# Reworked two-wait helper `hold` in the GNN and MoE kernel, with its use between the batch-norm statistics steps

A Trainium2 kernel in raw Bass, reviewed for correctness before it was run.

## The reference

~~~python
import numpy as np
import jax
import jax.numpy as jnp
def _softmax(x, axis=-1):
    return jax.nn.softmax(x, axis=axis)
def _gelu(x):
    return jax.nn.gelu(x, approximate=True)
def _silu(x):
    return jax.nn.silu(x)
def _sigmoid(x):
    return jax.nn.sigmoid(x)
def _layernorm(x, axis=-1, eps=1e-05):
    m = jnp.mean(x, axis=axis, keepdims=True)
    v = jnp.var(x, axis=axis, keepdims=True)
    return (x - m) / jnp.sqrt(v + eps)
def _scatter_add(tgt, idx, src, axis=0):
    return tgt.at[idx].add(src)
def _segment_sum(src, seg, n):
    return jax.ops.segment_sum(src, seg, n)
kernel_name = 'mk_gnn_ffn_d1_gnn_r8_071fa7'
def setup_inputs(seed: int=0):
    np.random.seed(seed)
    _w = jnp.asarray
    def _rec_inputs():
        import jax
        import jax.numpy as jnp
        _gk = jax.random.key(seed)
        x = -0.0003713 + 1 * jax.random.normal(jax.random.fold_in(_gk, 1), (6250, 256), jnp.float32)
        src = jax.random.randint(jax.random.fold_in(_gk, 2), (100000,), 0, 6250, jnp.int32)
        dst = jnp.minimum((6250 * jax.random.uniform(jax.random.fold_in(_gk, 3), (100000,)) ** 2.0).astype(jnp.int32), 49999)
        _o = jnp.argsort(dst, stable=True)
        src = src[_o]
        dst = dst[_o]
        edge_attr_96 = -4.21973e-05 + 0.999841 * jax.random.normal(jax.random.fold_in(_gk, 12), (100000, 96), jnp.float32)
        return (x, src, dst, edge_attr_96)
    x, src, dst, edge_attr_96 = _rec_inputs()
    def _L0_gnn_setup():
        import jax, jax.numpy as jnp
        import numpy as np
        N_NODES = 6250
        N_EDGES = 100000
        EDGE_F = 96
        NODE_F = 256
        GLOB_F = 64
        HIDDEN = 1024
        N_GRAPHS = 8
        MLP_IN = NODE_F + 3 * EDGE_F + GLOB_F
        key = jax.random.key(seed)
        ks = jax.random.split(key, 9)
        x = jax.random.normal(ks[0], (N_NODES, NODE_F), dtype=jnp.float32)
        edge_attr = jax.random.normal(ks[1], (N_EDGES, EDGE_F), dtype=jnp.float32)
        u = jax.random.normal(ks[2], (N_GRAPHS, GLOB_F), dtype=jnp.float32)
        W1 = jax.random.normal(ks[3], (MLP_IN, HIDDEN), dtype=jnp.float32) * (1.0 / np.sqrt(MLP_IN))
        b1 = jax.random.normal(ks[4], (HIDDEN,), dtype=jnp.float32) * 0.01
        W2 = jax.random.normal(ks[5], (HIDDEN, NODE_F), dtype=jnp.float32) * (1.0 / np.sqrt(HIDDEN))
        b2 = jax.random.normal(ks[6], (NODE_F,), dtype=jnp.float32) * 0.01
        edge_index = jax.random.randint(ks[7], (2, N_EDGES), 0, N_NODES, dtype=jnp.int64 if jax.config.jax_enable_x64 else jnp.int32)
        batch = jnp.sort(jax.random.randint(ks[8], (N_NODES,), 0, N_GRAPHS, dtype=jnp.int32))
        return {'x': x, 'edge_attr': edge_attr, 'u': u, 'W1': W1, 'b1': b1, 'W2': W2, 'b2': b2, 'edge_index': edge_index, 'batch': batch}
    _L0_gnn_all = _L0_gnn_setup()
    _L0_gnn_in = {k: v for k, v in _L0_gnn_all.items() if k in ('u', 'W1', 'b1', 'W2', 'b2')}
    del _L0_gnn_all
    def _L0_ffn_setup():
        import jax, jax.numpy as jnp
        import numpy as np
        B, S, H, F, E, K = (8, 512, 256, 512, 16, 2)
        EPS = 1e-05
        key = jax.random.key(seed)
        ks = jax.random.split(key, 9)
        sc = 0.02
        return {'x': jax.random.normal(ks[0], (B, S, H), dtype=jnp.float32), 'gate_w': jax.random.normal(ks[1], (H, E), dtype=jnp.float32) * sc, 'gate_b': jnp.zeros((E,), dtype=jnp.float32), 'w1': jax.random.normal(ks[2], (E, H, F), dtype=jnp.float32) * sc, 'b1': jnp.zeros((E, F), dtype=jnp.float32), 'w2': jax.random.normal(ks[3], (E, F, H), dtype=jnp.float32) * sc, 'b2': jnp.zeros((E, H), dtype=jnp.float32), 'gamma': jnp.ones((H,), dtype=jnp.float32), 'beta': jnp.zeros((H,), dtype=jnp.float32)}
    _L0_ffn_all = _L0_ffn_setup()
    _L0_ffn_in = {k: v for k, v in _L0_ffn_all.items() if k in ('gate_w', 'gate_b', 'w1', 'b1', 'w2', 'b2', 'gamma', 'beta')}
    del _L0_ffn_all
    return {'x': x, 'src': src, 'dst': dst, 'edge_attr_96': edge_attr_96, 'L0_gnn_u': _L0_gnn_in['u'], 'L0_gnn_W1': _L0_gnn_in['W1'], 'L0_gnn_b1': _L0_gnn_in['b1'], 'L0_gnn_W2': _L0_gnn_in['W2'], 'L0_gnn_b2': _L0_gnn_in['b2'], 'L0_ffn_gate_w': _L0_ffn_in['gate_w'], 'L0_ffn_gate_b': _L0_ffn_in['gate_b'], 'L0_ffn_w1': _L0_ffn_in['w1'], 'L0_ffn_b1': _L0_ffn_in['b1'], 'L0_ffn_w2': _L0_ffn_in['w2'], 'L0_ffn_b2': _L0_ffn_in['b2'], 'L0_ffn_gamma': _L0_ffn_in['gamma'], 'L0_ffn_beta': _L0_ffn_in['beta']}
def reference(x, src, dst, edge_attr_96, L0_gnn_u, L0_gnn_W1, L0_gnn_b1, L0_gnn_W2, L0_gnn_b2, L0_ffn_gate_w, L0_ffn_gate_b, L0_ffn_w1, L0_ffn_b1, L0_ffn_w2, L0_ffn_b2, L0_ffn_gamma, L0_ffn_beta):
    import jax
    import jax.numpy as jnp
    def _L0_gnn_ref(x, edge_attr, u, W1, b1, W2, b2, edge_index, batch):
        import jax, jax.numpy as jnp
        import numpy as np
        N_NODES = 6250
        N_EDGES = 100000
        EDGE_F = 96
        NODE_F = 256
        GLOB_F = 64
        HIDDEN = 1024
        N_GRAPHS = 8
        MLP_IN = NODE_F + 3 * EDGE_F + GLOB_F
        col = edge_index[1]
        n = x.shape[0]
        out1 = jax.ops.segment_sum(edge_attr, col, num_segments=n)
        cnt = jax.ops.segment_sum(jnp.ones((edge_attr.shape[0], 1), edge_attr.dtype), col, num_segments=n)
        out2 = jax.ops.segment_max(edge_attr, col, num_segments=n)
        out2 = jnp.where(cnt > 0, out2, jnp.zeros_like(out2))
        out3 = out1 / jnp.maximum(cnt, 1.0)
        h = jnp.concatenate([x, out1, out2, out3, u[batch]], axis=1)
        h = jax.nn.relu(h @ W1 + b1) @ W2 + b2
        return h + x
    def _L0_ffn_ref(x, gate_w, gate_b, w1, b1, w2, b2, gamma, beta):
        import jax, jax.numpy as jnp
        import numpy as np
        B, S, H, F, E, K = (8, 512, 256, 512, 16, 2)
        EPS = 1e-05
        gate_logits = x @ gate_w + gate_b
        topk_vals, topk_idx = jax.lax.top_k(gate_logits, K)
        topk_w = jax.nn.softmax(topk_vals, axis=-1)
        h = jax.nn.relu(jnp.einsum('bsh,ehf->bsef', x, w1) + b1)
        expert_out = jnp.einsum('bsef,efh->bseh', h, w2) + b2
        sel = jnp.take_along_axis(expert_out, topk_idx[:, :, :, None], axis=2)
        moe = jnp.sum(topk_w[..., None] * sel, axis=2)
        y = x + moe
        mu = jnp.mean(y, axis=-1, keepdims=True)
        var = jnp.var(y, axis=-1, keepdims=True)
        return (y - mu) / jnp.sqrt(var + EPS) * gamma + beta
    edge_index = jnp.stack([src, dst])
    batch0 = jnp.zeros((6250,), jnp.int32)
    x = x + _L0_gnn_ref(_layernorm(x, axis=-1), edge_attr_96, L0_gnn_u, L0_gnn_W1, L0_gnn_b1, L0_gnn_W2, L0_gnn_b2, edge_index, batch0)
    x = x + _L0_ffn_ref(_layernorm(x, axis=-1)[None], L0_ffn_gate_w, L0_ffn_gate_b, L0_ffn_w1, L0_ffn_b1, L0_ffn_w2, L0_ffn_b2, L0_ffn_gamma, L0_ffn_beta)[0]
    return x
_drawn_inputs = setup_inputs
def setup_inputs(seed=0):
    import zlib
    import numpy as np
    out = dict(_drawn_inputs(seed))
    spreads = {'L0_ffn_gate_b': (0.0, 0.384),
     'L0_ffn_b1': (0.0, 0.8),
     'L0_ffn_b2': (0.0, 0.367),
     'L0_ffn_gamma': (1.0, 0.2),
     'L0_ffn_beta': (0.0, 0.274)}
    factors = {'L0_gnn_b1': 8.0, 'L0_gnn_b2': 8.0, 'L0_ffn_w1': 3.094}
    for name, (base, spread) in spreads.items():
        noise = np.random.default_rng([zlib.crc32(name.encode()), seed]).standard_normal(out[name].shape)
        drawn = base * np.exp(spread * noise) if base else spread * noise
        out[name] = jnp.asarray(drawn.astype(out[name].dtype))
    for name, factor in factors.items():
        out[name] = (out[name] * factor).astype(out[name].dtype)
    return out
~~~

## The kernel before

This version failed with a semaphore race:

~~~text
SemaphoreRace: Activation (I-5064) waits for semaphore $131 xa_got0 >= 1, which can be met part-way through Activation (I-1116) (incremented it to 16): on hardware the wait may pass before all of it has landed.
~~~

Parts that the change does not touch are left out, as marked.

~~~python
from contextlib import ExitStack
import concourse.bass as bass
from concourse import mybir
ALU = mybir.AluOpType
ACT = mybir.ActivationFunctionType
AX_X = mybir.AxisListType.X
F32 = mybir.dt.float32
I32 = mybir.dt.int32
U32 = mybir.dt.uint32
P = 128
FMAX = 3.4028234663852886e38
EPS = 1e-5
ROUND = 12582912.0
class Area:
    def __init__(self, mem, lo, hi):
        self.mem, self.at, self.hi = mem, lo, hi
    def take(self, *shape, parts=P, dt=F32):
        n = 1
        for s in shape:
            n *= s
        assert self.at + n <= self.hi, (self.at, n, self.hi)
        ap = self.mem[0:parts, self.at:self.at + n]
        self.at += n + n % 2
        if dt is not F32:
            ap = ap.bitcast(dt)
        if len(shape) > 1:
            names = [f"d{i}" for i in range(len(shape))]
            sizes = {k: v for k, v in zip(names[1:], shape[1:])}
            ap = ap.rearrange(f"p ({' '.join(names)}) -> p {' '.join(names)}", **sizes)
        return ap
class Steps:
    def __init__(self, eng, sem, base=0):
        self.eng, self.sem, self.base, self.n = eng, sem, base, 0
    def mark(self, ins):
        ins.then_inc(self.sem, 1)
        self.n += 1
        return self.n
    def wait(self, n=None, alone=False):
        (hold if alone else type(self.eng).wait_ge)(*((self.eng, self.sem, self.base + (self.n if n is None else n))))
def in_pairs(eng, n, body, ahead=0):
    pairs = (n - ahead) // 2
    with eng.Fori(0, pairs) as g:
        body(g * 2, g, 0)
        body(g * 2 + 1, g, 1)
    for i in range(2 * pairs, n):
        body(i, i // 2, i % 2)
def hold(eng, sem, value):
    eng.wait_ge(sem, 1)
    eng.wait_ge(sem, value)
def after(i, g, b, n=1):
    return i + n, g + (b + n) // 2, (b + n) % 2
def gnn_moe_kernel(nc, x, dst, edge_attr, u, gW1, gb1, gW2, gb2, gate_w, gate_b,
                   ew1, eb1, ew2, eb2, gamma, beta, out):
    N, D = x.shape
    E, EF = edge_attr.shape
    GF = u.shape[1]
    HID = gW1.shape[1]
    NX, _, FF = ew1.shape
    NT = 125
    TILES = N // NT
    MACROS = TILES // 2
    M = 2 * NT
    DC, HC, FC = D // P, HID // P, FF // P
    T = 80
    PIECES = E // T
    CHUNKS = -(-PIECES // P)
    FULL = CHUNKS - 1
    LASTP = PIECES - FULL * P
    LEVEL = 2
    LEVELS = CHUNKS // LEVEL
    ROWS = 250
    ROWE = E // ROWS
    SB = 5
    SLOT_TILES = (2 * N - NX) // P + NX
    EW = DC * FF + FC * D
    OB = 5
    EJ = NX * TILES
    HID_U = D + 3 * EF
    LINKS = [(lo, min(lo + 512, CHUNKS * P)) for lo in range(0, CHUNKS * P, 512)]
    assert TILES * NT == N and PIECES * T == E and ROWS * ROWE == E and TILES % SB == 0
    s_sum = nc.dram_tensor("run_sum", [E, EF], F32).ap()
    s_max = nc.dram_tensor("run_max", [E, EF], F32).ap()
    carry = nc.dram_tensor("piece_carry", [PIECES, 2 * EF], F32).ap()
    xln_d = nc.dram_tensor("x_normed", [N, D], F32).ap()
    gnn_d = nc.dram_tensor("gnn_out", [N, D], F32).ap()
    x2_d = nc.dram_tensor("x2_normed", [N, D], F32).ap()
    x1b_d = nc.dram_tensor("x1_plus_beta", [N, D], F32).ap()
    ys_d = nc.dram_tensor("expert_rows", [SLOT_TILES * P, D], F32).ap()
# ... lines 89 to 97 left out
    with ExitStack() as ctx:
        def sem(name):
            return ctx.enter_context(nc.semaphore(name))
        TOTAL = 53200
        KEPT = 5600
        mem = ctx.enter_context(nc.sbuf_tensor("mem", [P, TOTAL], F32))
# ... lines 104 to 126 left out
        IX = k.take(TILES, 2, parts=NT, dt=U32)
        rowU = k.take(TILES, parts=NT, dt=U32)
        row_now = [k.take(1, parts=NT, dt=U32) for _ in range(SB)]
        MV = k.take(TILES, 2, parts=NT)
        rstd, nmr, sdv = (k.take(TILES, parts=NT) for _ in range(3))
        stat = [k.take(6, parts=NT) for _ in range(4)]
        gatef = k.take(MACROS, parts=1)
        gatei = k.take(MACROS, parts=1, dt=I32)
# ... lines 135 to 139 left out
        mvt = [k.take(2, parts=NT) for _ in range(2)]
        mvt2 = [k.take(2, 2, parts=NT) for _ in range(2)]
        WN = [k.take(NX, parts=NT) for _ in range(2)]
        sd2 = [k.take(1, parts=NT) for _ in range(2)]
# ... lines 144 to 159 left out
        EARLY = (LN2 - X2_END) // EW
# ... lines 161 to 166 left out
        WORK = a.at
        XN = [a.take(2, D, parts=NT) for _ in range(2)]
        GM = [a.take(2, EF, parts=NT) for _ in range(2)]
        GS = [a.take(2, EF, parts=NT) for _ in range(2)]
        GC = [a.take(2, 2 * EF, parts=NT) for _ in range(2)]
        IXn = [a.take(2, 2, parts=NT, dt=U32) for _ in range(2)]
        CS = [a.take(2, EF, parts=NT) for _ in range(2)]
        diff, take_c, take_p = (a.take(2, EF, parts=NT) for _ in range(3))
        RAW = [a.take(2, 2, EF, parts=NT) for _ in range(2)]
        NB = [a.take(2, 3, EF, parts=NT) for _ in range(2)]
        XT = [a.take(DC, M) for _ in range(2)]
        AT = [a.take(3, M, parts=EF) for _ in range(2)]
        H = a.take(HC, M)
        GO = [a.take(2, D, parts=NT) for _ in range(2)]
        WORK_END = a.at
# ... lines 182 to 184 left out
        L = a.take(CHUNKS * P, parts=64)
        CT = [a.take(3, P, parts=64) for _ in range(2)]
        CR = [a.take(2, EF) for _ in range(2)]
# ... lines 188 to 193 left out
        SR = [a.take(ROWE, parts=NT, dt=I32) for _ in range(SB)]
        XS = [a.take(2, D, parts=NT) for _ in range(2)]
        XA = [a.take(2, D, parts=NT) for _ in range(2)]
        XO = [a.take(2, D, parts=NT) for _ in range(2)]
# ... lines 198 to 209 left out
        OL = [a.take(OB, P, parts=NT) for _ in range(2)]
        OH = [a.take(OB, SLOT_TILES, parts=NT) for _ in range(2)]
# ... lines 212 to 215 left out
        XG = [a.take(D) for _ in range(2)]
# ... lines 217 to 219 left out
        YO = [a.take(D) for _ in range(2)]
        ER = [a.take(2, D, parts=NT) for _ in range(2)]
        EX = [a.take(D, parts=NT) for _ in range(2)]
        EB = [a.take(D, parts=NT) for _ in range(2)]
# ... lines 224 to 227 left out
        WT = [a.take(P, parts=NX) for _ in range(2)]
        ps = ctx.enter_context(nc.psum_tensor("ps", [P, 8 * 512], F32))
        def bank(n, lo=0, hi=512, parts=P):
            return ps[0:parts, n * 512 + lo:n * 512 + hi]
        ld_dst, ld_par, consts, consts_step = sem("ld_dst"), sem("ld_par"), sem("consts_ready"), sem("consts_step")
        dve_setup, dve_search, dve_counts = sem("dve_setup"), sem("firsts_counted"), sem("rows_counted")
        bc_firsts, bc_tails, heads_f, tails_f = sem("firsts_spread"), sem("tails_spread"), sem("firsts_float"), sem("tails_float")
# ... lines 235 to 238 left out
        xs_got = [sem(f"xs_got{i}") for i in range(2)]
        x_seen, stats_step, var_ready, sd_ready, rstd_ready = sem("x_seen"), sem("stats_step"), sem("var_ready"), sem("sd_ready"), sem("rstd_ready")
        xa_got = [sem(f"xa_got{i}") for i in range(2)]
        xo_ready = sem("xo_ready")
# ... lines 243 to 255 left out
        h_psum, h_ready, g_psum, g_out = sem("h_psum"), sem("h_ready"), sem("g_psum"), sem("g_out")
        go_stored = [sem(f"gnn_rows_stored{i}") for i in range(2)]
        ln_got = [sem(f"norm2_rows_got{i}") for i in range(2)]
        ln_read, ln_step, x1b_ready = sem("norm2_rows_read"), sem("norm2_step"), sem("x1b_ready")
        x1b_stored = [sem(f"x1b_stored{i}") for i in range(2)]
        x1_all, sd2_ready, n2_step = sem("x1_all"), sem("norm2_sd_ready"), sem("norm2_rstd_step")
        x2_st = [sem(f"x2_rows_stored{i}") for i in range(2)]
        x2_rows, x2_stored, x2_turned, x2_out, logits = sem("x2_rows"), sem("x2_stored"), sem("x2_turned"), sem("x2_turned_out"), sem("logits")
        route, prefix_in, prefix_out, gap_ready, e_gap, slots_in = sem("route_step"), sem("prefix_in"), sem("prefix_out"), sem("gap_ready"), sem("e_gap"), sem("hi_lo_ready")
        ol_ready, oh_ready, hot_used = sem("lo_hot_ready"), sem("hi_hot_ready"), sem("one_hots_used")
        slots_psum, slots_ready, pos_ready, texp_ready, w_loaded = sem("slots_psum"), sem("slots_ready"), sem("pos_ready"), sem("tile_experts_ready"), sem("expert_weights_loaded")
        slot_copied = sem("slot_copied")
        xg_got = [sem(f"slot_rows_got{i}") for i in range(2)]
        xt_psum, xt_ready, h1_psum, h1_ready = sem("xt_psum"), sem("xt_ready"), sem("h1_psum"), sem("h1_ready")
        h2_psum, h2_ready, y_psum, y_ready = sem("h2_psum"), sem("h2_ready"), sem("y_psum"), sem("y_ready")
        yo_stored = [sem(f"expert_rows_stored{i}") for i in range(2)]
        ys_all = sem("expert_rows_all")
        pos_copied, er_read = sem("pos_copied"), sem("combine_rows_read")
        er_got = [sem(f"combine_rows_got{i}") for i in range(2)]
        ex_got = [sem(f"combine_x_got{i}") for i in range(2)]
        ws_now, wt_psum, wt_ready, bias_psum, bias_read = sem("ws_now"), sem("wt_psum"), sem("wt_ready"), sem("bias_psum"), sem("bias_read")
        c_step, c_var, c_sd, c_nm, c_norm, c_last, c_out = (sem(f"combine_{n}") for n in ("step", "var", "sd", "shift", "norm", "last", "out"))
        out_stored = [sem(f"out_stored{i}") for i in range(2)]
        dve_free = sem("dve_done_with_route")
        def row(ap, parts):
            return ap.rearrange("(o n) -> o n", o=1).to_broadcast([parts, ap.shape[0]])
        def spread(ap, axis, n):
            shape = list(ap.shape)
            shape.insert(axis, n)
            return ap.unsqueeze(axis).to_broadcast(shape)
        block = ctx.enter_context(nc.Block())
        @block.sync
        def _(sp):
            sp.dma_start(Dst[:, 0:FULL, :], dst_rows[0:FULL * P, :].rearrange("(s p) t -> p s t", p=P)).then_inc(ld_dst, 16)
            sp.dma_start(Dst[0:LASTP, FULL, :], dst_rows[FULL * P:PIECES, :]).then_inc(ld_dst, 16)
            sp.dma_start(rowI, dst2[:, 0:1].rearrange("r o -> o r"), allow_slow_non_contiguous=True).then_inc(ld_dst, 16)
            sp.dma_start(tailI, dst_rows[:, T - 1:T].rearrange("r o -> o r"), allow_slow_non_contiguous=True).then_inc(ld_dst, 16)
            def load_x(i, g, b):
                sp.wait_ge(x_seen, i + 1)
                sp.dma_start(XS[b], by_macro(x)[bass.ds(i, 1)]).then_inc(xs_got[b], 16)
            in_pairs(sp, MACROS, load_x)
            sp.dma_start(Eb[0][:], edges_q[0:P]).then_inc(e_got[0], 16)
            sp.dma_start(Eb[1][:], edges_q[P:2 * P]).then_inc(e_got[1], 16)
            def edge_chunk(s, g, b):
                parts = LASTP if isinstance(s, int) and s == FULL else P
                sp.wait_ge(sum_scanned, s + 1)
                sp.dma_start(sum_q[bass.ds(s * P, parts)], Sb[0:parts]).then_inc(st_sum, 16)
                sp.wait_ge(max_scanned, s + 1)
                sp.dma_start(max_q[bass.ds(s * P, parts)], Eb[b][0:parts]).then_inc(st_max[b], 16)
# ... lines 305 to 310 left out
                if not isinstance(s, int) or s + 2 < CHUNKS:
                    more = LASTP if isinstance(s, int) and s + 2 == FULL else P
                    sp.dma_start(Eb[b][0:more], edges_q[bass.ds((s + 2) * P, more)]).then_inc(e_got[b], 16)
            in_pairs(sp, CHUNKS, edge_chunk, ahead=4)
# ... lines 315 to 366 left out
        def _(pool):
# ... lines 368 to 374 left out
            st.mark(pool.memset(epsc, EPS))
            st.mark(pool.iota(numbers, pattern=[[1, P]], base=0, channel_multiplier=0,
                              allow_small_or_imprecise_dtypes=True))
            st.mark(pool.iota(node, pattern=[[NT, TILES]], base=0, channel_multiplier=1,
                              allow_small_or_imprecise_dtypes=True))
            st.wait()
            pool.affine_select(out=ident, in_=ident, compare_op=ALU.not_equal, fill=1.0, base=0,
                               pattern=[[-1, P]], channel_multiplier=1)
            pool.affine_select(out=upper, in_=upper, compare_op=ALU.is_gt, fill=0.0, base=0,
                               pattern=[[1, NT]], channel_multiplier=-1)
            pool.affine_select(out=shift, in_=shift, compare_op=ALU.not_equal, fill=1.0, base=1,
                               pattern=[[-1, NT]], channel_multiplier=1)
            pool.affine_select(out=corner, in_=corner, compare_op=ALU.not_equal, fill=1.0, base=-(NT - 1),
                               pattern=[[-1000, NT]], channel_multiplier=1).then_inc(consts, 1)
            pool.wait_ge(rows_ready, 1)
            with pool.Fori(0, TILES // SB) as g:
                for b in range(SB):
                    hold(pool, row_read, g * SB + b + 1)
                    pool.tensor_copy(row_now[b], rowU[:, bass.ds(g * SB + b, 1)]).then_inc(row_copied, 1)
                    hold(pool, row_copied, g * SB + b + 1)
                    pool.indirect_dma_start(out=SR[b], out_offset=None, in_=dst2,
                                            in_offset=bass.IndirectOffsetOnAxis(row_now[b], 0)).then_inc(row_got[b], 16)
            pool.wait_ge(index_ready, 1)
            pool.wait_ge(setup_done, 2)
            def gather(i, g, b):
                level = pool.value_load(gatei[0:1, bass.ds(i, 1)], min_val=1, max_val=LEVELS)
                hold(pool, chunk_done, level * LEVEL)
                pool.wait_ge(turned, i + 1)
                pool.tensor_copy(IXn[b], IX[:, bass.ds(2 * i, 2), :]).then_inc(ix_copied, 1)
                hold(pool, ix_copied, i + 1)
                for lv in range(1, LEVELS + 1):
                    edges, pieces = min(E, lv * LEVEL * P * T), min(PIECES, lv * LEVEL * P)
                    with pool.If(level == lv):
                        for a in range(2):
                            last, before = (bass.IndirectOffsetOnAxis(IXn[b][:, a, n:n + 1], 0) for n in range(2))
                            pool.indirect_dma_start(out=GM[b][:, a, :], out_offset=None, in_=s_max[0:edges], in_offset=last).then_inc(gathered[b], 16)
                            pool.indirect_dma_start(out=GS[b][:, a, :], out_offset=None, in_=s_sum[0:edges], in_offset=last).then_inc(gathered[b], 16)
                            pool.indirect_dma_start(out=GC[b][:, a, :], out_offset=None, in_=carry[0:pieces], in_offset=before).then_inc(gathered[b], 16)
                pool.dma_start(XN[b], by_macro(xln_d)[bass.ds(i, 1)]).then_inc(gathered[b], 16)
            def join(i, g, b):
# ... lines 415 to 432 left out
            def slot_rows(i, g, b):
                hold(pool, xt_psum, i + 1)
                pool.tensor_copy(slot_now[b], slotU[:, bass.ds(i, 1)]).then_inc(slot_copied, 1)
                hold(pool, slot_copied, i + 1)
                pool.indirect_dma_start(out=XG[b], out_offset=None, in_=x2_d,
                                        in_offset=bass.IndirectOffsetOnAxis(slot_now[b], 0)).then_inc(xg_got[b], 16)
            in_pairs(pool, SLOT_TILES, slot_rows)
            pool.wait_ge(ys_all, 1)
            def expert_rows(i, g, b):
                hold(pool, er_read, i + 1)
                pool.tensor_copy(pos_now[b], posU[:, :, bass.ds(i, 1)].rearrange("p k o -> p (k o)")).then_inc(pos_copied, 1)
                hold(pool, pos_copied, i + 1)
                for kk in range(2):
                    pool.indirect_dma_start(out=ER[b][:, kk, :], out_offset=None, in_=ys_d,
# ... lines 447 to 449 left out
        def _(act):
            def param(dst_ap, src, slow=False):
                act.dma_start(dst_ap, src, allow_slow_non_contiguous=slow).then_inc(ld_par, 16)
            param(W1u, gW1[HID_U:HID_U + GF, :])
# ... lines 454 to 565 left out
        def _(pe):
            for sm, n in ((turned, 2), (turned_out, 1), (h_ready, 2), (g_psum, 2), (g_out, 1), (logits, 2), (x2_out, 2),
                          (hot_used, 2), (x2_turned, 2), (xt_psum, 2), (xt_ready, 2), (h1_ready, 2), (h2_ready, 2), (y_psum, 2), (y_ready, 2),
                          (bias_read, 2), (wt_psum, 2)):
                pe.sem_inc(sm, n)
            pe.wait_ge(consts, 1)
            pe.wait_ge(heads_f, 1)
            pe.matmul(bank(0, 0, ROWS, NT), ones[0:1, 0:NT], rowF, start=True, stop=True).then_inc(bc_firsts, 1)
# ... lines 574 to 581 left out
            pe.wait_ge(ends_ready, 1)
            pe.matmul(bank(5, 0, TILES, NT), shift, endn, start=True, stop=False)
            pe.matmul(bank(5, 1, TILES, NT), corner, endn[:, 0:TILES - 1], start=False, stop=True).then_inc(starts_psum, 1)
            pe.wait_ge(index_ready, 1)
            pe.wait_ge(cbias_ready, 1)
# ... lines 587 to 595 left out
            def layer1(i, g, b):
                pe.wait_ge(turned_out, i + 2)
                for hc in range(HC):
                    pe.wait_ge(h_ready, i * HC + hc + 1)
                    h = bank(3 + hc % 2, 0, M)
                    for c in range(DC):
                        pe.matmul(h, W1x[:, c, hc * P:(hc + 1) * P], XT[b][:, c, :], start=(c == 0), stop=False)
                    for s in range(3):
                        ins = pe.matmul(h, W1a[:, s, hc * P:(hc + 1) * P], AT[b][:, s, :], start=False, stop=(s == 2))
                    ins.then_inc(h_psum, 1)
            def layer2(i, g, b):
# ... lines 607 to 644 left out
            slots = bank(0, 0, SLOT_TILES)
            pe.matmul(slots, zeros[0:NT, 0:P], ones[0:NT, 0:SLOT_TILES], start=True, stop=False)
            for kk in range(2):
                def place(n, g, b, kk=kk):
                    pe.wait_ge(oh_ready, n + 1 + kk * (TILES // OB))
                    for m in range(OB):
                        ins = pe.matmul(slots, OL[b][:, m, :], OH[b][:, m, :], start=False, stop=False)
                    ins.then_inc(hot_used, 1)
                in_pairs(pe, TILES // OB, place)
            pe.matmul(slots, zeros[0:NT, 0:P], ones[0:NT, 0:SLOT_TILES], start=False, stop=True).then_inc(slots_psum, 1)
            pe.wait_ge(slots_ready, 1)
            pe.wait_ge(texp_ready, 1)
# ... lines 657 to 707 left out
        def _(dve):
# ... lines 709 to 713 left out
            st = Steps(dve, dve_setup)
            def op(ins, then=None):
                st.mark(ins)
                st.wait()
            st.mark(dve.memset(Lrow, 0.0))
            dve.wait_ge(ld_dst, 4 * 16)
            dve.tensor_copy(rowF, rowI).then_inc(heads_f, 1)
            st.mark(dve.tensor_copy(tailF, tailI))
            st.wait()
            dve.tensor_tensor(Lrow[:, 1:PIECES], tailF[:, 1:PIECES], tailF[:, 0:PIECES - 1], ALU.is_equal).then_inc(tails_f, 1)
            dve.wait_ge(consts, 1)
            dve.wait_ge(bc_firsts, 1)
            dve.sem_inc(dve_search, 1)
            with dve.Fori(0, TILES) as j:
                dve.wait_ge(dve_search, j + 1)
                dve.scalar_tensor_tensor(out=junk[:, 0:ROWS], in0=bank(0, 0, ROWS, NT), scalar=node[:, bass.ds(j, 1)],
                                         in1=ones[0:NT, 0:ROWS], op0=ALU.is_le, op1=ALU.mult,
                                         accum_out=firsts[:, bass.ds(j, 1)]).then_inc(dve_search, 1)
            dve.wait_ge(dve_search, TILES + 1)
            op(dve.tensor_scalar(firsts, firsts, 1.0, 0.0, ALU.subtract, ALU.max))
            dve.tensor_copy(rowU, firsts).then_inc(rows_ready, 1)
            def stats(i, g, b):
                s1 = Steps(dve, stats_step, i * 5)
                dve.wait_ge(xs_got[b], (g + 1) * 16)
                for a in range(2):
                    s1.mark(dve.bn_stats(stat[2 * b + a], XS[b][:, a, :]))
                s1.wait()
                for a in range(2):
                    ins = dve.bn_aggr(mvt2[b][:, a, :], stat[2 * b + a])
                    s1.mark(ins)
                s1.wait()
                s1.mark(dve.tensor_copy(MV[:, bass.ds(2 * i, 2), :], mvt2[b]))
                dve.sem_inc(x_seen, 1)
                assert s1.n == 5
            in_pairs(dve, MACROS, stats)
            dve.wait_ge(stats_step, MACROS * 5)
            dve.sem_inc(var_ready, 1)
            with dve.Fori(0, TILES // SB) as g:
                for b in range(SB):
                    dve.wait_ge(row_got[b], (g + 1) * 16)
                    dve.wait_ge(row_read, g * SB + b + SB)
                    dve.scalar_tensor_tensor(out=junk, in0=SR[b], scalar=node[:, bass.ds(g * SB + b, 1)],
                                             in1=ones[0:NT], op0=ALU.is_le, op1=ALU.mult,
                                             accum_out=inrow[:, bass.ds(g * SB + b, 1)]).then_inc(row_read, 1)
            dve.wait_ge(row_read, TILES + SB)
            dve.scalar_tensor_tensor(out=endn, in0=firsts, scalar=float(ROWE), in1=inrow, op0=ALU.mult, op1=ALU.add).then_inc(ends_ready, 1)
            dve.wait_ge(sd_ready, 1)
            op(dve.reciprocal(rstd, sdv))
            op(dve.scalar_tensor_tensor(out=nmr, in0=MV[:, :, 0], scalar=-1.0, in1=rstd, op0=ALU.mult, op1=ALU.mult))
            dve.sem_inc(rstd_ready, 1)
            dve.wait_ge(starts_psum, 1)
            op(dve.tensor_copy(startn, bank(5, 0, TILES, NT)))
            op(dve.tensor_tensor(tA, endn, startn, ALU.subtract))
            op(dve.tensor_scalar(has, tA, 1.0, None, ALU.min))
            op(dve.tensor_scalar(tA, tA, 1.0, None, ALU.max))
            op(dve.reciprocal(tB, tA))
            op(dve.tensor_tensor(rch, tB, has, ALU.mult))
            op(dve.tensor_scalar(tA, endn, 1.0, 0.0, ALU.subtract, ALU.max))
            op(dve.tensor_copy(IX[:, :, 0], tA))
            op(dve.tensor_scalar(tB, tA, 1.0 / T, -0.5 + 0.5 / T, ALU.mult, ALU.add))
            op(dve.tensor_scalar(tB, tB, ROUND, None, ALU.add))
            op(dve.tensor_scalar(tB, tB, ROUND, None, ALU.subtract))
            op(dve.tensor_scalar(tA, tB, 1.0, 0.0, ALU.subtract, ALU.max))
            op(dve.tensor_copy(IX[:, :, 1], tA))
            op(dve.tensor_scalar(tB, tB, float(T), None, ALU.mult))
            op(dve.tensor_tensor(cp, startn, tB, ALU.is_lt))
            op(dve.tensor_scalar(cb, cp, 1.0, FMAX, ALU.subtract, ALU.mult))
            op(dve.memset(gatef, float(LEVELS)))
            op(dve.tensor_scalar(gatef[:, 0:MACROS - 1], startn[0:1, 2:TILES:2], 1.0, 0.0, ALU.subtract, ALU.max))
            op(dve.tensor_scalar(gatef[:, 0:MACROS - 1], gatef[:, 0:MACROS - 1], 1.0 / (T * P * LEVEL), 0.5 + 0.5 / (T * P * LEVEL), ALU.mult, ALU.add))
            op(dve.tensor_scalar(gatef, gatef, ROUND, None, ALU.add))
            op(dve.tensor_scalar(gatef, gatef, ROUND, None, ALU.subtract))
            op(dve.tensor_copy(gatei, gatef))
            dve.sem_inc(index_ready, 1)
# ... lines 788 to 790 left out
            for n, (lo, hi) in enumerate(LINKS):
                st.mark(dve.tensor_copy(L[:, lo:hi], bank(1 + n, 0, hi - lo, 64)))
            st.wait()
            dve.sem_inc(setup_done, 1)
            op(dve.tensor_scalar(L[32:64], L[32:64], 2.0, -1.0, ALU.mult, ALU.add))
            op(dve.tensor_scalar(L[32:64], L[32:64], FMAX, None, ALU.mult))
            op(dve.memset(Kk, 1.0))
            op(dve.tensor_tensor(Kk[:, 0:FULL, 1:T], Dst[:, 0:FULL, 1:T], Dst[:, 0:FULL, 0:T - 1], ALU.is_equal))
            op(dve.tensor_tensor(Kk[0:LASTP, FULL, 1:T], Dst[0:LASTP, FULL, 1:T], Dst[0:LASTP, FULL, 0:T - 1], ALU.is_equal))
            op(dve.tensor_scalar(Kx, Kk, 2.0, -1.0, ALU.mult, ALU.add))
            op(dve.tensor_scalar(Kx, Kx, FMAX, None, ALU.mult))
            op(dve.memset(CT[1][0:32], 0.0))
            op(dve.memset(CT[1][32:64], -FMAX))
            def edges(s, g, b):
                parts = LASTP if isinstance(s, int) and s == FULL else P
                now = bass.ds(s, 1)
                dve.wait_ge(e_got[b], (g + 1) * 16)
# ... lines 808 to 819 left out
                for n, rows in enumerate((Sb, Eb[b])):
                    for q in range(4):
                        s1.mark(dve.transpose(CT[b][32 * n:32 * n + 32, :, 32 * q:32 * q + 32],
                                              rows[32 * q:32 * q + 32, T - 1, :].rearrange("p (b c) -> p b c", b=3)))
                s1.wait()
                for n, (mask, o0, o1) in enumerate(((L[0:32], ALU.mult, ALU.add), (L[32:64], ALU.min, ALU.max))):
                    for r in range(3):
                        s1.mark(dve.tensor_tensor_scan(out=CT[b][32 * n:32 * n + 32, r, :], data0=mask[:, bass.ds(s * P, P)], data1=CT[b][32 * n:32 * n + 32, r, :],
                                                       initial=CT[1 - b][32 * n:32 * n + 32, r, P - 1:P], op0=o0, op1=o1))
                s1.wait()
                for n in range(2):
                    for q in range(4):
                        s1.mark(dve.transpose(CR[b][32 * q:32 * q + 32, n, :].rearrange("p (b c) -> p b c", b=3),
                                              CT[b][32 * n:32 * n + 32, :, 32 * q:32 * q + 32]))
                s1.wait()
                assert s1.n == 22
                dve.sem_inc(carry_ready, 1)
            in_pairs(dve, CHUNKS, edges, ahead=2)
            def norm2(i, g, b):
                s1 = Steps(dve, ln_step, i * 9)
                two = bass.ds(2 * i, 2)
                dve.wait_ge(ln_got[b], (g + 1) * 48)
                dve.wait_ge(x1b_stored[b], (g + 1) * 16)
                s1.mark(dve.tensor_tensor(Lg[b], Lg[b], b2bc, ALU.add))
                s1.wait()
                s1.mark(dve.tensor_tensor(Lg[b], Lg[b], Ln[b], ALU.add))
                s1.wait()
                s1.mark(dve.tensor_tensor(Lg[b], Lg[b], Lx[b], ALU.add))
                s1.wait()
                s1.mark(dve.tensor_copy(X2[:, two, :], Lg[b]))
                for a in range(2):
                    s1.mark(dve.bn_stats(stat[2 * b + a], Lg[b][:, a, :]))
                dve.tensor_tensor(Lb[b], Lg[b], betabc, ALU.add).then_inc(x1b_ready, 1)
                dve.wait_ge(x1b_ready, i + 1)
                s1.wait()
                dve.sem_inc(ln_read, 1)
                for a in range(2):
                    s1.mark(dve.bn_aggr(mvt2[b][:, a, :], stat[2 * b + a]))
                s1.wait()
                s1.mark(dve.tensor_copy(MV[:, two, :], mvt2[b]))
                assert s1.n == 9
            dve.wait_ge(chunk_done, CHUNKS)
            in_pairs(dve, MACROS, norm2)
            dve.wait_ge(ln_step, MACROS * 9)
            dve.sem_inc(x1_all, 1)
            dve.wait_ge(sd2_ready, 1)
            op(dve.reciprocal(rstd, sdv))
            def norm2_rows(i, g, b):
                dve.wait_ge(x2_turned, i + 1)
                dve.wait_ge(x2_st[b], (g + 1) * 16)
                for a in range(2):
                    j = bass.ds(2 * i + a, 1)
                    ins = dve.tensor_scalar(X2now[b][:, a, :], X2[:, j, :], MV[:, j, 0], rstd[:, j], ALU.subtract, ALU.mult)
                ins.then_inc(x2_rows, 1)
            in_pairs(dve, MACROS, norm2_rows)
            def each_tile(v):
                return spread(v, 1, TILES)
            def each_expert(v):
                return spread(v, 2, NX)
# ... lines 879 to 881 left out
            st.mark(dve.memset(keepm, 1.0))
            st.wait()
            op(dve.memset(keepm[:, :, 0:1], 0.0))
            dve.wait_ge(logits, MACROS + 2)
# ... lines 886 to 903 left out
            op(dve.tensor_scalar(eN, incl[:, :, TILES - 1], 1.0 / P, 0.5 - 0.5 / P, ALU.mult, ALU.add))
            op(dve.tensor_scalar(eN, eN, ROUND, None, ALU.add))
            op(dve.tensor_scalar(eN, eN, ROUND, None, ALU.subtract))
            op(dve.tensor_tensor_scan(out=eI, data0=ones[0:NT, 0:NX], data1=eN, initial=0.0, op0=ALU.mult, op1=ALU.add))
            op(dve.tensor_tensor(eE, eI, eN, ALU.subtract))
            op(dve.tensor_scalar(eE, eE, float(P), None, ALU.mult))
            op(dve.tensor_tensor(tcmp, spread(eI[0:1], 1, SLOT_TILES), spread(numbers[0:1, 0:SLOT_TILES], 2, NX), ALU.is_le))
            op(dve.tensor_reduce(tsum, tcmp, AX_X, ALU.add))
            op(dve.tensor_scalar(tsum, tsum, float(NX - 1), None, ALU.min))
            dve.tensor_copy(texp, tsum).then_inc(texp_ready, 1)
            op(dve.tensor_tensor(incl, incl, tot, ALU.subtract))
# ... lines 915 to 923 left out
            op(dve.tensor_scalar(hiq, loq, 1.0 / P, -0.5 + 0.5 / P, ALU.mult, ALU.add))
            op(dve.tensor_scalar(hiq, hiq, ROUND, None, ALU.add))
            op(dve.tensor_scalar(hiq, hiq, ROUND, None, ALU.subtract))
            op(dve.scalar_tensor_tensor(out=loq.rearrange(flat2), in0=hiq.rearrange(flat2), scalar=-float(P), in1=loq.rearrange(flat2), op0=ALU.mult, op1=ALU.add))
            for kk in range(2):
# ... lines 929 to 939 left out
            dve.wait_ge(e_gap, 1)
            op(dve.tensor_scalar(tB, v0[:, 1, :], 1.0, None, ALU.add))
            op(dve.reciprocal(wsel[:, 0, :], tB))
            op(dve.tensor_tensor(wsel[:, 1, :], wsel[:, 0, :], v0[:, 1, :], ALU.mult))
# ... lines 944 to 960 left out
                if not isinstance(i, int) or i + 2 < SLOT_TILES:
                    take_slots(*after(i, g, b, 2))
                take_y(i, g, b)
            take_slots(0, 0, 0)
            take_slots(1, 0, 1)
            take_hidden(0, 0, 0)
            in_pairs(dve, SLOT_TILES, expert_step, ahead=2)
            def combine(i, g, b):
                j = bass.ds(i, 1)
                s1 = Steps(dve, c_step, i * 7)
                dve.wait_ge(wt_psum, i + 1)
                dve.tensor_copy(WN[b], Ws[:, j, :]).then_inc(ws_now, 1)
                dve.wait_ge(ex_got[b], (g + 1) * 32)
                dve.wait_ge(er_got[b], (g + 1) * 32)
                dve.wait_ge(bias_psum, i + 1)
                s1.mark(dve.tensor_tensor(Y1[b], bank(2 + b, 0, D, NT), EX[b], ALU.add))
                s1.wait()
                dve.sem_inc(bias_read, 1)
                s1.mark(dve.scalar_tensor_tensor(out=Y1[b], in0=ER[b][:, 0, :], scalar=wsel[:, 0, j], in1=Y1[b], op0=ALU.mult, op1=ALU.add))
                s1.wait()
                s1.mark(dve.scalar_tensor_tensor(out=Y2[b], in0=ER[b][:, 1, :], scalar=wsel[:, 1, j], in1=Y1[b], op0=ALU.mult, op1=ALU.add))
                s1.wait()
                dve.sem_inc(er_read, 1)
                s1.mark(dve.bn_stats(stat[b], Y2[b]))
                s1.wait()
                s1.mark(dve.bn_aggr(mvt[b], stat[b]))
                s1.wait()
                dve.sem_inc(c_var, 1)
                dve.wait_ge(c_sd, i + 1)
                s1.mark(dve.reciprocal(rs2[b], sd2[b]))
                s1.wait()
                s1.mark(dve.scalar_tensor_tensor(out=nm2[b], in0=mvt[b][:, 0:1], scalar=-1.0, in1=rs2[b], op0=ALU.mult, op1=ALU.mult))
                s1.wait()
                dve.sem_inc(c_nm, 1)
                assert s1.n == 7
            def finish(i, g, b):
                dve.wait_ge(c_norm, i + 1)
                dve.wait_ge(out_stored[b], (g + 1) * 16)
                dve.tensor_tensor(Y4[b], Y3[b], gammabc, ALU.mult).then_inc(c_last, 1)
                dve.wait_ge(c_last, i + 3)
                dve.tensor_tensor(Y4[b], Y4[b], EB[b], ALU.add).then_inc(c_out, 1)
            def combine_step(i, g, b):
                if not isinstance(i, int) or i + 1 < TILES:
                    combine(*after(i, g, b))
                finish(i, g, b)
            combine(0, 0, 0)
            in_pairs(dve, TILES, combine_step, ahead=1)
_INS = ['x', 'dst', 'edge_attr_96', 'L0_gnn_u', 'L0_gnn_W1', 'L0_gnn_b1', 'L0_gnn_W2', 'L0_gnn_b2', 'L0_ffn_gate_w',
        'L0_ffn_gate_b', 'L0_ffn_w1', 'L0_ffn_b1', 'L0_ffn_w2', 'L0_ffn_b2', 'L0_ffn_gamma', 'L0_ffn_beta']
_OUTS = [((6250, 256), 'float32')]
def kernel(**inputs):
# ... lines 1012 to 1014 left out
    from concourse.bass_utils import run_bass_kernel_spmd as _run
    nc = _bacc.Bacc("TRN2", target_bir_lowering=False, num_devices=1)
    arrays, args = {}, []
    for name in _INS:
        a = _np.ascontiguousarray(inputs[name])
        arrays[f"in_{name}_dram"] = a
        args.append(nc.dram_tensor(f"in_{name}_dram", a.shape, _mybir.dt.from_np(a.dtype), kind="ExternalInput").ap())
    for i, (shape, dtype) in enumerate(_OUTS):
        dt = _mybir.dt.from_np(_np.dtype(dtype))
        args.append(nc.dram_tensor(f"out_{i}_dram", shape, dt, kind="ExternalOutput").ap())
# ... lines 1025 to 1029 left out
~~~

## The change

The kernel places a second wait ahead of certain semaphore waits through a helper called `hold`. The change makes that leading wait a wait on `consts`, which the Pool engine raises once by 1 after building its constants, so that no DMA semaphore is tested at a partial value. `hold` moves inside the kernel to reach `consts`, and `Steps.wait` becomes a plain wait again. The three waits between `bn_stats` and `bn_aggr` on the Vector engine now go through `hold`.

~~~diff
--- before.py
+++ after.py
@@ -34,20 +34,17 @@
     def mark(self, ins):
         ins.then_inc(self.sem, 1)
         self.n += 1
         return self.n
-    def wait(self, n=None, alone=False):
-        (hold if alone else type(self.eng).wait_ge)(*((self.eng, self.sem, self.base + (self.n if n is None else n))))
+    def wait(self, n=None):
+        self.eng.wait_ge(self.sem, self.base + (self.n if n is None else n))
 def in_pairs(eng, n, body, ahead=0):
     pairs = (n - ahead) // 2
     with eng.Fori(0, pairs) as g:
         body(g * 2, g, 0)
         body(g * 2 + 1, g, 1)
     for i in range(2 * pairs, n):
         body(i, i // 2, i % 2)
-def hold(eng, sem, value):
-    eng.wait_ge(sem, 1)
-    eng.wait_ge(sem, value)
 def after(i, g, b, n=1):
     return i + n, g + (b + n) // 2, (b + n) % 2
 def gnn_moe_kernel(nc, x, dst, edge_attr, u, gW1, gb1, gW2, gb2, gate_w, gate_b,
                    ew1, eb1, ew2, eb2, gamma, beta, out):
@@ -276,8 +273,11 @@
         ws_now, wt_psum, wt_ready, bias_psum, bias_read = sem("ws_now"), sem("wt_psum"), sem("wt_ready"), sem("bias_psum"), sem("bias_read")
         c_step, c_var, c_sd, c_nm, c_norm, c_last, c_out = (sem(f"combine_{n}") for n in ("step", "var", "sd", "shift", "norm", "last", "out"))
         out_stored = [sem(f"out_stored{i}") for i in range(2)]
         dve_free = sem("dve_done_with_route")
+        def hold(eng, sem, value):
+            eng.wait_ge(consts, 1)
+            eng.wait_ge(sem, value)
         def row(ap, parts):
             return ap.rearrange("(o n) -> o n", o=1).to_broadcast([parts, ap.shape[0]])
         def spread(ap, axis, n):
             shape = list(ap.shape)
@@ -736,12 +736,11 @@
                 s1 = Steps(dve, stats_step, i * 5)
                 dve.wait_ge(xs_got[b], (g + 1) * 16)
                 for a in range(2):
                     s1.mark(dve.bn_stats(stat[2 * b + a], XS[b][:, a, :]))
-                s1.wait()
-                for a in range(2):
-                    ins = dve.bn_aggr(mvt2[b][:, a, :], stat[2 * b + a])
-                    s1.mark(ins)
+                hold(dve, stats_step, i * 5 + s1.n)
+                for a in range(2):
+                    s1.mark(dve.bn_aggr(mvt2[b][:, a, :], stat[2 * b + a]))
                 s1.wait()
                 s1.mark(dve.tensor_copy(MV[:, bass.ds(2 * i, 2), :], mvt2[b]))
                 dve.sem_inc(x_seen, 1)
                 assert s1.n == 5
@@ -850,9 +849,9 @@
                 for a in range(2):
                     s1.mark(dve.bn_stats(stat[2 * b + a], Lg[b][:, a, :]))
                 dve.tensor_tensor(Lb[b], Lg[b], betabc, ALU.add).then_inc(x1b_ready, 1)
                 dve.wait_ge(x1b_ready, i + 1)
-                s1.wait()
+                hold(dve, ln_step, i * 9 + s1.n)
                 dve.sem_inc(ln_read, 1)
                 for a in range(2):
                     s1.mark(dve.bn_aggr(mvt2[b][:, a, :], stat[2 * b + a]))
                 s1.wait()
@@ -981,9 +980,9 @@
                 s1.mark(dve.scalar_tensor_tensor(out=Y2[b], in0=ER[b][:, 1, :], scalar=wsel[:, 1, j], in1=Y1[b], op0=ALU.mult, op1=ALU.add))
                 s1.wait()
                 dve.sem_inc(er_read, 1)
                 s1.mark(dve.bn_stats(stat[b], Y2[b]))
-                s1.wait()
+                hold(dve, c_step, i * 7 + s1.n)
                 s1.mark(dve.bn_aggr(mvt[b], stat[b]))
                 s1.wait()
                 dve.sem_inc(c_var, 1)
                 dve.wait_ge(c_sd, i + 1)
~~~

## The check

The check is the build for the chip, then a run in the instruction-level simulator with its race detector on. The run must end, and the outputs must be finite and agree with the reference within bounds. The ways it can end:

A. it passes
B. a data race: two accesses to the same memory (SBUF, PSUM or DRAM) that nothing orders, a PSUM bank conflict among them
C. a semaphore race: a wait that different increments can meet, or an increment or clear that is not ordered with a wait and can change what the wait sees
D. deadlock or hang: instructions wait on each other for ever, whether the build finds the cycle, the simulator stops, or the run times out
E. NaN or inf turns up in an output or on the way
F. wrong values: finite, but they differ from the reference by more than the check allows
G. a read of memory that was never written or still holds another tile's data, or an access out of bounds
H. the build refuses the kernel: no space, an operand or instruction that the hardware rules do not allow, or a check of the builder such as low-precision accumulation
I. the chip stops the program with an error

## The review, before the run

**The reported failure.** The old `hold` began with `eng.wait_ge(sem, 1)`. On `xa_got0`, which a DMA raises by 16, the value 1 can be seen while the load is still landing. The Trainium skill's page "DMA: Bandwidth & Descriptors" says only the full 16 means the data has landed. The new first wait is `eng.wait_ge(consts, 1)`. The only visible increment of `consts` is `.then_inc(consts, 1)` on the `corner` `affine_select`. It is a compute increment of 1, so it has no partial state. The second wait keeps the full value, so every `hold` orders at least as much as before.

**Deadlock through `consts`.** Pool raises `consts` before its first visible `hold`, and the visible setup waits only on its own `st`. DVE has already passed `dve.wait_ge(consts, 1)` before `stats`. An early `hold` on the scalar engine only waits for Pool's setup, which needs nothing visible from that engine. Nothing visible clears `consts`.

**Counts at the three edited waits.**
- `stats`: two `bn_stats` give `i*5 + 2` at the `hold`, two `bn_aggr` give 4, the copy gives 5. Over 25 macros that is 125, which matches `dve.wait_ge(stats_step, MACROS * 5)`.
- `norm2`: three adds, a copy and two `bn_stats` give `i*9 + 6` at the `hold`, then 8, then 9. The total is 225 and matches. `ln_read` is still raised only after `x1b_ready` and `ln_step` have been waited for.
- `combine`: three arithmetic steps and `bn_stats` give `i*7 + 4` at the `hold`, then 5, 6, 7, as asserted.

At each of these waits, exactly the awaited number of increments has been issued. No later increment can stand in for an unfinished one. The explicit bases equal the bases of `Steps`, so the values are unchanged.

**Reused buffers.**
- `mvt2[b]`: trip i+1 waits for `(i+1)*5+2`, which includes the copy of trip i, before trip i+2 overwrites it.
- `XS[b]`: both `bn_stats` are waited for before `x_seen` rises. The loader's `x_seen >= i+1` is sound if the seed, not shown, is 2.
- `mvt[b]`, `rs2[b]`, `nm2[b]`: `finish(i)` waits for `c_norm >= i+1` before `combine(i+2)` writes them.
- `SR[b]`, `row_now[b]`: with a seed of 5, `row_read >= n+1` means use n-5 is over. DVE had waited for that load on `row_got[b]`.
- `XG`, `ER` and their index copies: `xt_psum` is seeded with 2, and `er_read` appears to be too. Each gives two trips of distance.
- `gathered[b]`: seven DMAs give 112 per use; the consuming wait is not shown.

**Scope and signatures.** `hold` is now a closure defined after `consts` and before the engine blocks run. `Steps.wait` no longer names it. No visible call passes `alone=`. An unseen call that did would raise a `TypeError` at build, but removing the parameter would normally have brought such a call into the diff.

**Operands and numerics.** No shape, dtype, address, PSUM bank or arithmetic changes. The extra waits repeat a semaphore already in use, so no semaphore is added. Each extra wait is a constant compare.

**Least trust.** The scalar-engine section is hidden, and that is where the old error arose. The message shows only the first fault, in the first normalisation, so expert weight loads, routing and combine may never have run in the earlier version. A hidden DMA semaphore shared by two loads in flight would be the likeliest next report. The visible loops use one semaphore per buffer index `b`, shared by the loads of that index, and wait for full multiples of 16, 32 or 48, which argues against it.

Chances: A 0.66, B 0.09, C 0.09, D 0.04, E 0.01, F 0.05, G 0.02, H 0.03, I 0.01.

Forecast: A.

## The result

The version passed the check.

## Why

**The first wait of `hold`.** The earlier run decides this place. It stopped with "waits for semaphore $131 xa_got0 >= 1, which can be met part-way through Activation (I-1116) (incremented it to 16)". In that version `hold` began with `eng.wait_ge(sem, 1)`. For a semaphore that one DMA raises by 16, a threshold of 1 is a value on the way up.

The Trainium skill's page "DMA: Bandwidth & Descriptors" says the increments below 16 do not tell which bytes have landed. The full wait on the next line would still have ordered the data, but the checker refuses the partial wait itself.

The call that reached `xa_got0` is in left-out lines. The diff touches no other wait that could have produced the value 1, so the pass ties the report to `hold`.

**The replacement.** `eng.wait_ge(consts, 1)` tests a semaphore with one visible increment, `.then_inc(consts, 1)` on the `corner` select. The step is 1 and the threshold is 1, so there is no value in between. It is not in the list that PE seeds with `pe.sem_inc(sm, n)`, and no visible line clears it. Once met it stays met for every later trip.

Nothing is lost by dropping the old test. Every visible `hold` value is at least 1, so the second wait already implied it.

**No cycle through `consts`.** In Pool's code the `corner` select comes before the first visible `hold(pool, row_read, ...)`. On DVE, `dve.wait_ge(consts, 1)` comes before `stats`, so the added waits there are already met. A `hold` on Pool placed above `corner` would have made Pool wait for its own later instruction for ever (not run).

**The three edited DVE waits.** The values equal what has been issued at that point.
- `stats`: two `bn_stats`, so `i * 5 + 2`, and 125 in all for 25 macros.
- `norm2`: three adds, one copy and two `bn_stats`, so `i * 9 + 6`, and 225 in all.
- `combine`: three arithmetic steps and one `bn_stats`, so `i * 7 + 4`.

Each base repeats the one given to `Steps` (`i * 5`, `i * 9`, `i * 7`), so the values are those of the `s1.wait()` they replace. In `stats` and `combine`, a smaller base could have let `bn_aggr` read `stat` before `bn_stats` had written it. At any of the three, a larger one would have made DVE wait for increments that stand later in its own stream. Neither was run.

Code order alone does not replace these waits. The page "VectorE: DVE Perf Modes" says the pipeline drain does not make a read after a write on the same engine safe.

**Buffers behind those waits.** `stat[2 * b + a]` is written again two trips later, and the `s1.wait()` after `bn_aggr` has closed its reads by then. `XS[b]` is released by `dve.sem_inc(x_seen, 1)` only after both `bn_stats` have been waited for.

**Names.** `hold` now stands after `consts` and before the blocks. `Steps.wait` lost `alone`. The build went through, so no call that it traced still passes it.

**Not settled.** The new `consts` waits on DVE order nothing that was not already ordered. No run shows the new first wait without the three DVE edits, or those edits alone, so their own effect is unknown. The seeds of `x_seen`, `row_read` and `er_read` and most of the scalar-engine code are in left-out lines. The pass speaks for them only as a whole.

## On a chip

No chip run is shown, so timing and results on silicon stay open. The page "ScalarE: Activation LUTs" says activation functions are table approximations with per-function error budgets.

## The review in hindsight

The forecast was right. The step that decided it was reading the one visible increment of `consts` as a compute increment of 1 with "no partial state". It then showed that Pool raises it before its first visible `hold`. The counts 2 of 5, 6 of 9 and 4 of 7 closed another way to fail, a wait set too low or too high.

There is one real gap. The review followed `mvt2`, `XS` and `mvt` but never named `stat`, the buffer that the three edited waits protect most directly. Its reuse is safe, and the `s1.wait()` after each `bn_aggr` shows it.

The remark that later stages may never have run in the earlier version was fair, since that run gave only one report. The worry about a hidden DMA semaphore shared by two loads did not come true.

## What to carry to other kernels

When a helper adds a preliminary wait to a semaphore passed in as an argument, check it against every kind of semaphore it can receive. A threshold of 1 that suits a compute increment is a partial value for a DMA that adds 16, and where the wait can be met part-way through that DMA, the checker refuses it even when a full wait follows. If the preliminary wait moves to another semaphore, find that semaphore's increments and its raiser's place in code order. When a counted wait is rewritten by hand, recount the increments issued before it.
